# A change to a kernel

A Trainium2 kernel in raw Bass. Each change is traced through the code before it is run; then its result is given, and at the end why.

## The inputs

The reference program's inputs, by name, type and shape:

~~~text
x: float32 [128, 128, 128]
adj: float32 [128, 128, 128]
L0_gnn_epsilon: float32 []
L0_gnn_W1: float32 [128, 512]
L0_gnn_b1: float32 [512]
L0_gnn_rms_weight: float32 [512]
L0_gnn_W2: float32 [512, 128]
L0_gnn_b2: float32 [128]
L0_ffn_gate_w: float32 [128, 16]
L0_ffn_gate_b: float32 [16]
L0_ffn_w1: float32 [16, 128, 256]
L0_ffn_b1: float32 [16, 256]
L0_ffn_w2: float32 [16, 256, 128]
L0_ffn_b2: float32 [16, 128]
L0_ffn_gamma: float32 [128]
L0_ffn_beta: float32 [128]
~~~

## The kernel

This version passes the check below. Parts that the changes do not touch are left out, as marked.

~~~python
import concourse.bass as bass
from concourse import mybir
from contextlib import ExitStack
P = 128
NB = 128
GB = 4
NG = NB // GB
D = 128
H = 512
HC = H // P
E = 16
TOPK = 2
F = 256
FC = F // P
TOK = NB * P
ROW = D + 4
TILE = 256
TH = TILE // P
CAP = TOK + TILE
NT = TOK * TOPK // TILE + E - 1
CAP_T = CAP // TILE
FIRST = 8
CUTS = tuple(range(4, 26, 3))
FULL_AT = 29
NS = len(CUTS) + 2
NQ = NS * E
WROW = F + FC * D + FC
SKIP = 1 << 20
RING = 3
RING2 = 6
LN_EPS = 1e-5
RMS_EPS = 1e-6
def gnn_moe(nc, x, adj_t, eps, w1, b1, rms_w, w2, b2, gate_w, gate_b, w_exp, b2_exp, gamma, beta, out):
    fp32, bf16, i32, u32 = mybir.dt.float32, mybir.dt.bfloat16, mybir.dt.int32, mybir.dt.uint32
    ALU, ACT, AX = mybir.AluOpType, mybir.ActivationFunctionType, mybir.AxisListType
    dispatched = nc.dram_tensor("dispatched", [(E + 1) * CAP, ROW], fp32, kind="Internal").ap()
    combined = nc.dram_tensor("combined", [TOK * TOPK, D], fp32, kind="Internal").ap()
    r_row = nc.dram_tensor("r_row", [RING, GB, P], fp32, kind="Internal").ap()
    b2_split = nc.dram_tensor("b2_split", [3, E * D], bf16, kind="Internal").ap()
    combined_by_node = combined.rearrange("(n b k) d -> n b k d", n=P, k=TOPK)
    ctx = ExitStack()
    with ctx:
        def sb(name, shape, dt=fp32):
            return ctx.enter_context(nc.sbuf_tensor(name, shape, dt))
        def sem(name):
            return ctx.enter_context(nc.semaphore(name))
        def ring_of(name, n):
            return [sem(f"{name}{k}") for k in range(n)]
# ... lines 49 to 52 left out
        before = sb("before", [P, P], bf16)
# ... lines 54 to 68 left out
        ln_eps = sb("ln_eps", [P, 1])
# ... lines 70 to 82 left out
        xs = sb("xs", [P, NB, D])
        adj_sb = sb("adj_sb", [P, RING, GB, P])
        bn = sb("bn", [P, 2, RING, GB, 3])
        msv = sb("msv", [P, RING, GB])
        sd = sb("sd", [P, 3, RING, GB])
        rs = sb("rs", [P, 3, RING, GB])
# ... lines 89 to 122 left out
        first_table = sb("first_table", [1, FIRST, 2], i32)
# ... lines 124 to 128 left out
        table = sb("table", [1, NT, 2], i32)
        pad_row = sb("pad_row", [1, E], i32)
        pad = sb("pad", [P, TH, ROW])
        tin = sb("tin", [P, RING2, TH, ROW])
        wts = sb("wts", [P, RING2, WROW])
        tut = sb("tut", [P, 2, TILE])
        hid = sb("hid", [P, 2, FC, TILE])
        tdest = sb("tdest", [P, RING2, TH], i32)
        share = sb("share", [P, 2, TH, TOPK])
        share_sum = sb("share_sum", [P, 2, TH])
        share_inv = sb("share_inv", [P, 2, TH])
        gate = sb("gate", [P, 2, TH])
        tout = sb("tout", [P, RING2, TH, D])
        moe = sb("moe", [P, RING, GB, TOPK, D])
        n3 = room[:, 0:RING * GB * D].rearrange("p (k j d) -> p k j d", k=RING, j=GB)
        g3 = xn
        o3 = agg[:].rearrange("p k (j d) -> p k j d", d=D)
        bank = [ctx.enter_context(nc.psum_tensor(f"bank{k}", [P, 512], fp32)) for k in range(8)]
        h_ps, agg_ps, out_ps, q_ps, misc_ps = bank[0:4], bank[4], bank[5], bank[6], bank[7]
        tut_ps, hid_ps, exp_ps = bank[0:2], bank[2:4], bank[4:6]
        y_ps = bank[0:RING]
        w1_in = sem("w1_in")
        eps_in = sem("eps_in")
        mid_in = sem("mid_in")
        late_in = sem("late_in")
        made = sem("made")
        ini = sem("ini")
# ... lines 156 to 219 left out
        tin_in = ring_of("tin_in", RING2)
        wts_in = ring_of("wts_in", RING2)
        t_tr = sem("t_tr")
        t_ut = sem("t_ut")
        t_h = sem("t_h")
        t_relu = sem("t_relu")
        t_exp = sem("t_exp")
        t_sum = sem("t_sum")
        t_inv = sem("t_inv")
        t_gate = sem("t_gate")
        t_o = sem("t_o")
        beta_in = sem("beta_in")
        t_out = sem("t_out")
        t_scat = ring_of("t_scat", RING2)
# ... lines 234 to 236 left out
        p_sd = sem("p_sd")
        p_rs = sem("p_rs")
# ... lines 239 to 243 left out
        def count(i, n, per=1, each=RING):
            return per * n if i is None else i * (per * each) + per * n
        def has(i, g, n=NG):
            return i is not None or 0 <= g < n
        def pipeline(eng, step, first, lead, turns, last, each=RING):
            for t in range(first, lead):
                step(None, t)
            with eng.Fori(0, turns) as i:
                for k in range(each):
                    step(i, lead + k)
            for t in range(lead + turns * each, last):
                step(None, t)
        P1 = (-7, 7, (NG - 7 - 7) // RING, NG + 3)
        P2 = (-1, 7, (NB - 2) // RING2, NT + 1)
        P3 = (-2, 7, (NG - 2 - 7) // RING, NG + 3)
        N_MADE = 6
        N_MADE2 = 16
        def pad_rows(r):
            return dispatched[bass.ds(r, TILE), :].rearrange("(p a) w -> p a w", a=TH)
        block = ctx.enter_context(nc.Block())
        @block.sync
        def _(sp):
            sp.dma_start(w1_sb[:], w1).then_inc(w1_in, 16)
            sp.dma_start(b1_sb[:], b1).then_inc(w1_in, 16)
            def step(i, t):
                g = t + 7
                if has(i, g):
                    k = g % RING
                    if g >= RING:
                        sp.wait_ge(bn_done[0], count(i, g - RING + 1))
                    b = count(i, g, GB)
                    sp.dma_start(xs[:, bass.ds(b, GB), :], x[:, bass.ds(b, GB), :]).then_inc(x_in[k], 16)
                g = t + 5
                if has(i, g):
                    k = g % RING
                    if g >= RING:
                        sp.wait_ge(agg_done, count(i, g - RING + 1))
                    sp.dma_start(adj_sb[:, k], adj_t[:, bass.ds(count(i, g, GB), GB), :]).then_inc(adj_in[k], 16)
                g = t + 1
                if has(i, g):
                    k = g % RING
                    sp.wait_ge(rb_out, count(i, g + 1))
                    sp.dma_start(r_row[k], rms_r[:, k, :]).then_inc(r_moved[k], 16)
                    sp.wait_ge(r_moved[k], count(i, g // RING + 1, 16, 1))
                    sp.dma_start(rms_b[:, k], r_row[k].rearrange("j n -> (j n)").partition_broadcast(P))\
                        .then_inc(rb_in[k], 16)
                if i is None and t == -5:
                    sp.dma_start(w2_sb[:], w2).then_inc(mid_in, 16)
            pipeline(sp, step, *P1)
            sp.wait_ge(b2_cut, 1)
            sp.dma_start(b2_split.rearrange("k (e d) -> e k d", d=D), b2e_part[:]).then_inc(b2_moved, 16)
            sp.wait_ge(b2_moved, 16)
            sp.dma_start(b2e[:], b2_split).then_inc(b2_in, 16)
            sp.wait_ge(made2, N_MADE2)
            sp.dma_start(pad_rows(E * CAP), pad[:]).then_inc(padded, 16)
            def tile_step(i, t, entries=table):
                n = t + 4
                if has(i, n, NT):
                    k = n % RING2
                    at = count(i, n, 1, RING2)
                    _, (r, w) = nc.values_load_multi_w_load_instructions(
                        entries[0:1, bass.ds(at, 1), :].rearrange("p t q -> p (t q)"),
                        engines=[mybir.EngineType.SP], min_val=0, max_val=E * CAP)
                    w = nc.s_assert_within(w, 0, (E - 1) * P)
                    if n >= RING2:
                        sp.wait_ge(t_out, count(i, n - RING2 + 1, 1, RING2))
                    sp.dma_start(tin[:, k], dispatched[bass.ds(r, TILE), :].rearrange("(a p) w -> p a w", p=P))\
                        .then_inc(tin_in[k], 16)
                    sp.dma_start(wts[:, k], w_exp[bass.ds(w, P), :]).then_inc(wts_in[k], 16)
            sp.wait_ge(first_done, 1)
            for k in range(RING):
                sp.wait_ge(scattered[k], 16 * GB * TOPK * len(range(k, FULL_AT, RING)))
            for n in range(RING2):
                tile_step(None, n - 4, first_table)
            sp.wait_ge(pad_done, 1)
            _, starts = nc.values_load_multi_w_load_instructions(
                pad_row[0:1, 0:E // 2], engines=[mybir.EngineType.SP], min_val=0, max_val=E * CAP)
            for r in starts:
                sp.dma_start(pad_rows(r), pad[:]).then_inc(padded, 16)
            for n in range(RING2, FIRST):
                tile_step(None, n - 4, first_table)
            sp.wait_ge(padded, 16 * (E + 1))
            sp.wait_ge(table_done, 1)
            for k in range(RING):
                sp.wait_ge(scattered[k], 16 * GB * TOPK * len(range(k, NG, RING)))
            pipeline(sp, tile_step, FIRST - 4, FIRST - 4, (NT - FIRST) // RING2, NT, RING2)
            for k in range(RING2):
                sp.wait_ge(t_scat[k], 16 * TH * len(range(k, NT, RING2)))
            def post_step(i, t):
                g = t + 2
                if has(i, g):
                    k = g % RING
                    if g >= RING:
                        sp.wait_ge(p_y, count(i, g - RING + 1))
                    sp.dma_start(moe[:, k], combined_by_node[:, bass.ds(count(i, g, GB), GB)])\
                        .then_inc(moe_in[k], 16)
                g = t - 3
                if has(i, g):
                    k = g % RING
                    sp.wait_ge(p_o, count(i, g + 1))
                    sp.dma_start(out[:, bass.ds(count(i, g, GB), GB), :], o3[:, k]).then_inc(stored[k], 16)
            pipeline(sp, post_step, *P3)
            for k in range(RING):
                sp.wait_ge(stored[k], 16 * len(range(k, NG, RING)))
        @block.gpsimd
        def _(pool):
            nc.gpsimd.memset(ident[:], 0.0).then_inc(ini, 1)
            nc.gpsimd.memset(ln_eps[:], LN_EPS).then_inc(made, 1)
            nc.gpsimd.memset(ln_eps4[:], 4 * LN_EPS).then_inc(made, 1)
            nc.gpsimd.memset(rms_eps[:], RMS_EPS).then_inc(made, 1)
            nc.gpsimd.memset(ones_f[:], 1.0).then_inc(made, 1)
            pool.wait_ge(ini, 1)
            nc.gpsimd.affine_select(out=ident[:], in_=ident[:], compare_op=ALU.not_equal, fill=1.0, base=0,
                                    pattern=[[-1, P]], channel_multiplier=1).then_inc(made, 1)
            nc.gpsimd.memset(ones_b[:], 1.0).then_inc(made, 1)
            nc.gpsimd.memset(before[:], 1.0).then_inc(ini2, 1)
            nc.gpsimd.memset(rows[:], 0.0).then_inc(ini2, 1)
            nc.gpsimd.memset(pad[:], 0.0).then_inc(ini2, 1)
            nc.gpsimd.memset(carry[:, 0], 0.0).then_inc(made2, 1)
            nc.gpsimd.iota(iota_e[:], pattern=[[1, E]], base=0, channel_multiplier=0).then_inc(made2, 1)
            nc.gpsimd.iota(base_i[:], pattern=[[CAP, E]], base=0, channel_multiplier=0).then_inc(made2, 1)
            nc.gpsimd.iota(iota_ti[:], pattern=[[P, 2]], base=0, channel_multiplier=1).then_inc(made2, 1)
            pool.wait_ge(ini2, 3)
            nc.gpsimd.affine_select(out=before[:], in_=before[:], compare_op=ALU.is_gt, fill=0.0, base=0,
                                    pattern=[[1, P]], channel_multiplier=-1).then_inc(made2, 1)
            for values, full, back in ((cap_t[:], CAP_T, (1 - E) * CAP_T), (jump[:, 1], 1, 1 - E)):
                nc.gpsimd.memset(values[:, :, 0:E - 1], float(full)).then_inc(made2, 1)
                nc.gpsimd.memset(values[:, 0:NS - 1, E - 1:E], float(back)).then_inc(made2, 1)
                nc.gpsimd.memset(values[:, NS - 1:NS, E - 1:E], float(full)).then_inc(made2, 1)
            for k in range(RING):
                nc.gpsimd.iota(rows[:, k, :, :, D:D + 1].bitcast(i32).rearrange("p b c o -> p (b c) o"),
                               pattern=[[1, GB * TOPK], [1, 1]], base=(k - RING) * GB * TOPK,
                               channel_multiplier=NB * TOPK).then_inc(made2, 1)
            nc.gpsimd.iota(pad[:, :, D:D + 1].bitcast(i32), pattern=[[0, TH], [0, 1]], base=SKIP,
                           channel_multiplier=0).then_inc(made2, 1)
            nc.gpsimd.memset(hot[:], 0.0).then_inc(made2, 1)
            pool.wait_ge(made2, N_MADE2)
            def step(i, t):
                g = t - 3
                if has(i, g):
                    k = g % RING
                    pool.wait_ge(slot_done, count(i, g + 1))
                    pool.wait_ge(dest_done, count(i, g + 1))
                    pool.wait_ge(gap_done, count(i, g + 1))
                    pool.nop(nofuse=True)
                    for n in range(GB * TOPK):
                        nc.gpsimd.indirect_dma_start(
                            dispatched, bass.IndirectOffsetOnAxis(slot_i[:, k, n:n + 1], 0),
                            rows[:, k, n // TOPK, n % TOPK, :], None).then_inc(scattered[k], 16)
            pipeline(pool, step, *P1)
            def tile_step(i, t):
                n = t - 1
                if has(i, n, NT):
                    k = n % RING2
                    pool.wait_ge(t_out, count(i, n + 1, 1, RING2))
                    pool.nop(nofuse=True)
                    for a in range(TH):
                        nc.gpsimd.indirect_dma_start(
                            combined, bass.IndirectOffsetOnAxis(tdest[:, k, a:a + 1], 0),
                            tout[:, k, a, :], None, bounds_check=TOK * TOPK - 1, oob_is_err=False)\
                            .then_inc(t_scat[k], 16)
            pipeline(pool, tile_step, *P2, RING2)
        @block.tensor
        def _(pe):
            pe.wait_ge(w1_in, 32)
            pe.wait_ge(made, N_MADE)
            for c in range(HC):
                last = nc.tensor.transpose(h_ps[0][:, c * P:(c + 1) * P], w1_sb[:, c * P:(c + 1) * P], ident[:])
            last.then_inc(gram_tr, 1)
            pe.wait_ge(gram_ev, 3)
            for c in range(HC):
                nc.tensor.matmul(h_ps[1][:, 0:D], w1t_sb[:, c, :], w1t_sb[:, c, :],
                                 start=(c == 0), stop=(c == HC - 1))
            for c in range(HC):
# ... lines 418 to 422 left out
            def step(i, t):
                def hidden(c):
                    if t >= 1:
                        pe.wait_ge(z_done, count(i, HC * (t - 1) + c + 1, 1, RING * HC))
                    nc.tensor.matmul(h_ps[c][:, :], w1_sb[:, c * P:(c + 1) * P], agg[:, t % RING],
                                     start=True, stop=True).then_inc(h_done, 1)
                def out_layer(g, graphs):
                    for j in graphs:
                        for c in range(HC):
                            last = nc.tensor.matmul(out_ps[:, j * D:(j + 1) * D],
                                                    work[:, g % RING, c, j * P:(j + 1) * P], w2_sb[:, c, :],
                                                    start=(c == 0), stop=(c == HC - 1))
                    return last
# ... lines 436 to 467 left out
                if has(i, g):
                    k = g % RING
                    pe.wait_ge(rs_done[2], count(i, g + 1))
                    if has(i, g + 1):
                        pe.wait_ge(agg_out, count(i, g + 2))
                    nc.tensor.transpose(agg_ps[0:GB, 0:P], rs[:, 2, k, :], ident[:]).then_inc(rb_done, 1)
                g = t + 2
                if has(i, g):
# ... lines 476 to 525 left out
                if i is None and t == NG - 1:
                    pe.wait_ge(hist_done, NS - 1)
                    pe.wait_ge(ms_out, NG)
                    for j in range(GB):
                        last = nc.tensor.matmul(q_ps[:, 0:(NS - 1) * E].rearrange("p (s e) -> p s e", e=E), ones_b[:],
                                                hist[:, :, j, :], start=(j == 0), stop=(j == GB - 1))
                    last.then_inc(past_done, 1)
            pipeline(pe, step, *P1)
            pe.wait_ge(carry_done, NG)
            pe.wait_ge(slote_done, NG)
            pe.wait_ge(ms_out, NG)
            for j in range(GB):
                last = nc.tensor.matmul(misc_ps[:, 0:E], ones_b[:], carry[:, NG % RING, j, :],
                                        start=(j == 0), stop=(j == GB - 1))
            last.then_inc(tot_done, 1)
            pe.wait_ge(cols_done, 1)
            for q in range(2):
                for half in range(2):
                    last = nc.tensor.transpose(q_ps[0:1, (2 * q + half) * P:(2 * q + half + 1) * P],
                                               t_c[:, q, half:half + 1], ident[:])
            last.then_inc(rows_done, 1)
            def tile_step(i, t):
                n = t - 1
                if has(i, n, NT):
                    e = pe.value_load(table[0:1, bass.ds(count(i, n, 1, RING2), 1), 1], min_val=0,
                                      max_val=(E - 1) * D)
                n = t + 1
                if has(i, n, NT):
                    k = n % RING2
                    pe.wait_ge(tin_in[k], count(i, n // RING2 + 1, 16, 1))
                    if n >= 2:
                        pe.wait_ge(t_ut, count(i, n - 1, 1, RING2))
                    for a in range(TH):
                        last = nc.tensor.transpose(tut_ps[n % 2][:, a * P:(a + 1) * P], tin[:, k, a, 0:D],
                                                   ident[:])
                    last.then_inc(t_tr, 1)
                n = t
                if has(i, n, NT):
                    k = n % RING2
                    pe.wait_ge(wts_in[k], count(i, n // RING2 + 1, 16, 1))
                    pe.wait_ge(t_ut, count(i, n + 1, 1, RING2))
                    if n >= 2:
                        pe.wait_ge(t_relu, count(i, n - 1, 1, RING2))
                    for c in range(FC):
                        last = nc.tensor.matmul(hid_ps[n % 2][:, c * TILE:(c + 1) * TILE],
                                                wts[:, k, c * P:(c + 1) * P], tut[:, n % 2, :],
                                                start=True, stop=True)
                    last.then_inc(t_h, 1)
                n = t - 1
                if has(i, n, NT):
                    k = n % RING2
                    pe.wait_ge(t_relu, count(i, n + 1, 1, RING2))
                    if n >= 2:
                        pe.wait_ge(t_out, count(i, n - 1, 1, RING2))
                    nc.tensor.matmul(exp_ps[n % 2][:, 0:TH * D].rearrange("p (a d) -> p a d", d=D), ones_b[0:3, :],
                                     b2e[0:3, bass.ds(e, D)].unsqueeze(1).broadcast_to([3, TH, D]),
                                     start=True, stop=False)
                    for a in range(TH):
                        for c in range(FC):
                            last = nc.tensor.matmul(exp_ps[n % 2][:, a * D:(a + 1) * D],
                                                    hid[:, n % 2, c, a * P:(a + 1) * P],
                                                    wts[:, k, F + c * D:F + (c + 1) * D],
                                                    start=False, stop=(a == TH - 1 and c == FC - 1))
                    last.then_inc(t_o, 1)
            pe.wait_ge(x1_done, NG)
            pe.wait_ge(table_done, 1)
            pe.wait_ge(b2_in, 16)
            pipeline(pe, tile_step, *P2, RING2)
            def post_step(i, t):
                g = t
                if has(i, g):
                    k = g % RING
                    pe.wait_ge(moe_in[k], count(i, g // RING + 1, 16, 1))
                    if g >= RING:
                        pe.wait_ge(p_n, count(i, g - RING + 1))
                    nc.tensor.matmul(y_ps[k][:, :], ident[:], moe[:, k, :, 0, :], start=True, stop=False)
                    nc.tensor.matmul(y_ps[k][:, :], ident[:], moe[:, k, :, 1, :], start=False, stop=True)\
                        .then_inc(p_y, 1)
            pipeline(pe, post_step, *P3)
        @block.scalar
        def _(act):
            act.dma_start(eps_sb[:], eps.partition_broadcast(P)).then_inc(eps_in, 16)
            act.dma_start(rms_sb[:], rms_w).then_inc(eps_in, 16)
            act.dma_start(gw_sb[:], gate_w).then_inc(mid_in, 16)
            act.dma_start(b2_sb[:], b2.partition_broadcast(P)).then_inc(mid_in, 16)
# ... lines 611 to 616 left out
            def step(i, t):
                g = t + 3
                if has(i, g):
                    act.wait_ge(bn_done[0], count(i, g + 1))
                    nc.scalar.activation(sd[:, 0, g % RING, :], bn[:, 0, g % RING, :, 2], ACT.Sqrt,
                                         bias=ln_eps[:, 0:1], scale=1.0 / D).then_inc(sd_done[0], 1)
                g = t - 2
                if has(i, g):
                    act.wait_ge(bn_done[1], count(i, g + 1))
                    nc.scalar.activation(sd[:, 1, g % RING, :], bn[:, 1, g % RING, :, 2], ACT.Sqrt,
                                         bias=ln_eps4[:, 0:1], scale=4.0 / D).then_inc(sd_done[1], 1)
                g = t + 1
                if has(i, g):
                    act.wait_ge(ms_out, count(i, g + 1))
                    nc.scalar.activation(sd[:, 2, g % RING, :], msv[:, g % RING], ACT.Sqrt, bias=rms_eps[:, 0:1],
                                         scale=1.0 / H).then_inc(sd_done[2], 1)
                g = t + 2
                if has(i, g):
# ... lines 635 to 675 left out
                if has(i, g):
                    for c in range(HC):
                        act.wait_ge(z_done, count(i, HC * g + c + 1, 1, RING * HC))
                        z = work[:, g % RING, c, :]
                        nc.scalar.activation(z, z, ACT.Silu, scale=rms_sb[:, c:c + 1]).then_inc(s_done, 1)
            pipeline(act, step, *P1)
            act.wait_ge(pad_done, 1)
            _, starts = nc.values_load_multi_w_load_instructions(
                pad_row[0:1, E // 2:E], engines=[mybir.EngineType.Activation], min_val=0, max_val=E * CAP)
            for r in starts:
                act.dma_start(pad_rows(r), pad[:]).then_inc(padded, 16)
            def tile_step(i, t):
                n = t
                if has(i, n, NT):
                    k = n % RING2
                    if n >= 2:
                        act.wait_ge(t_o, count(i, n - 1, 1, RING2))
                    act.wait_ge(t_h, count(i, n + 1, 1, RING2))
                    for c in range(FC):
                        last = nc.scalar.activation(
                            hid[:, n % 2, c, :], hid_ps[n % 2][:, c * TILE:(c + 1) * TILE], ACT.Relu,
                            bias=wts[:, k, F + FC * D + c:F + FC * D + c + 1], scale=2.0)
                    last.then_inc(t_relu, 1)
                    if n >= 2:
                        act.wait_ge(t_gate, count(i, n - 1, 1, RING2))
                    nc.scalar.activation(share[:, n % 2], tin[:, k, :, D + 1:D + 1 + TOPK], ACT.Exp)\
                        .then_inc(t_exp, 1)
            pipeline(act, tile_step, *P2, RING2)
            def post_step(i, t):
                g = t - 1
                if has(i, g):
                    k = g % RING
                    if g >= RING:
                        act.wait_ge(p_g, count(i, g - RING + 1))
                    act.wait_ge(p_nb, count(i, g + 1))
                    act.nop(nofuse=True)
                    for j in range(GB):
                        last = nc.scalar.activation(n3[:, k, j, :], y_ps[k][:, j * D:(j + 1) * D], ACT.Identity,
                                                    bias=nb[:, 0, k, j:j + 1], scale=rs[:, 0, k, j:j + 1])
                    last.then_inc(p_n, 1)
                g = t
                if has(i, g):
                    k = g % RING
                    act.wait_ge(p_bn, count(i, g + 1))
                    nc.scalar.activation(sd[:, 0, k, :], bn[:, 0, k, :, 2], ACT.Sqrt, bias=ln_eps[:, 0:1],
                                         scale=1.0 / D)\
                        .then_inc(p_sd, 1)
            pipeline(act, post_step, *P3)
        @block.vector
        def _(dve):
            n = [0]
            def link(ins):
                n[0] += 1
                ins.then_inc(tab, 1)
                dve.wait_ge(tab, n[0])
            def setup_gram():
# ... lines 732 to 737 left out
                dve.wait_ge(eps_in, 32)
                nc.vector.tensor_scalar(eps_ident[:], ident[:], eps_sb[:, 0:1], None, ALU.mult)\
                    .then_inc(eps_made, 1)
                dve.wait_ge(gram_mm, 1)
                nc.vector.tensor_copy(gram[:], h_ps[1][:, 0:D]).then_inc(gram_out, 1)
                nc.vector.tensor_scalar(cross[:], h_ps[2][:, 0:1], 2.0, None, ALU.mult).then_inc(gram_out, 1)
                nc.vector.tensor_copy(b1_norm[:], h_ps[3][:, 0:1]).then_inc(gram_out, 1)
                dve.wait_ge(eps_made, 1)
                dve.wait_ge(gram_out, 3)
            def setup_out():
                dve.wait_ge(mid_in, 16 * 4)
                nc.vector.tensor_scalar(gw2_sb[:], gw_sb[:], 2.0, None, ALU.mult).then_inc(gw2_made, 1)
            def setup_tiles():
                dve.wait_ge(made2, N_MADE2)
                dve.wait_ge(late_in, 16 * 3)
                link(nc.vector.tensor_copy(base_e[:], base_i[:]))
                link(nc.vector.tensor_copy(iota_t[:], iota_ti[:]))
                link(nc.vector.tensor_copy(iota_ef[:], iota_e[:]))
                link(nc.vector.tensor_copy(b2e_part[:, 0], b2e_sb[:]))
                link(nc.vector.tensor_tensor(b2e_rest[:, 0], b2e_sb[:], b2e_part[:, 0], ALU.subtract))
                link(nc.vector.tensor_copy(b2e_part[:, 1], b2e_rest[:, 0]))
                link(nc.vector.tensor_tensor(b2e_rest[:, 1], b2e_rest[:, 0], b2e_part[:, 1], ALU.subtract))
                nc.vector.tensor_copy(b2e_part[:, 2], b2e_rest[:, 1]).then_inc(b2_cut, 1)
            def tiles_of(totals, s, n, more):
                link(nc.vector.tensor_scalar(nt_i[:, 0, s:s + n, :], totals, float(more), None, ALU.add))
                link(nc.vector.tensor_single_scalar(nt_i[:, 1, s:s + n, :], nt_i[:, 0, s:s + n, :],
                                                    TILE.bit_length() - 1, op=ALU.arith_shift_right))
            def running_sum(s, n):
                for step in range(4):
                    a, b = run[:, step % 2, s:s + n, :], run[:, (step + 1) % 2, s:s + n, :]
                    link(nc.vector.tensor_tensor(b[:, :, E // 2:], a[:, :, E // 2:],
                                                 a[:, :, E // 2 - (1 << step):E // 2 + E - (1 << step)], ALU.add))
            flat = lambda a: a.rearrange("p s e -> p (s e)")
            def segments(s, n):
                link(nc.vector.tensor_tensor(run[:, 0, s:s + n, E // 2:], upto_t[:, s + 1:s + 1 + n, :],
                                             upto_t[:, s:s + n, :], ALU.subtract))
                running_sum(s, n)
                link(nc.vector.tensor_tensor(end_t[:, s:s + n, :], run[:, 0, s:s + n, E // 2:],
                                             sum_t[:, s:s + n].unsqueeze(2).broadcast_to([P, n, E]), ALU.add))
                link(nc.vector.tensor_tensor(flat(jump[:, 0, s:s + n]), flat(upto_t[:])[:, s * E + 1:(s + n) * E + 1],
                                             flat(upto_t[:])[:, (s + 1) * E:(s + n + 1) * E], ALU.subtract))
                link(nc.vector.tensor_tensor(jump[:, 0, s:s + n], jump[:, 0, s:s + n], cap_t[:, s:s + n], ALU.add))
# ... lines 780 to 806 left out
            def pair_statistics(ln, k, q, rows_of_two):
                return nc.vector.bn_stats(bn[:, ln, k, 2 * q:2 * q + 2, :].rearrange("p j s -> p (j s)"),
                                          rows_of_two.rearrange("p j d -> p d j"))
            def statistics(ln, i, g):
                for q in range(GB // 2):
                    last = pair_statistics(ln, g % RING, q, xs[:, bass.ds(count(i, g, GB) + 2 * q, 2), :])
                last.then_inc(bn_done[ln], 1)
            def scales(kind, i, g):
                k = g % RING
                dve.wait_ge(sd_done[kind], count(i, g + 1))
                nc.vector.reciprocal(rs[:, kind, k], sd[:, kind, k]).then_inc(rs_done[kind], 1)
            def offset(ln, i, g):
                k = g % RING
                dve.wait_ge(rs_done[ln], count(i, g + 1))
                nc.vector.scalar_tensor_tensor(out=nb[:, ln, k], in0=bn[:, ln, k, :, 1], scalar=-1.0,
                                               in1=rs[:, ln, k], op0=ALU.mult, op1=ALU.mult)\
                    .then_inc(nb_done[ln], 1)
# ... lines 824 to 964 left out
            link(nc.vector.tensor_tensor(t_r[:], t_s[:, 0], iota_t[:], ALU.add))
            link(nc.vector.tensor_scalar(t_c[:, 0], t_r[:], float(TILE), float(E * CAP), ALU.mult, ALU.min))
            nc.vector.tensor_scalar(t_c[:, 1], t_s[:, 1], float(E - 1), float(P), ALU.min, ALU.mult)\
                .then_inc(cols_done, 1)
            dve.wait_ge(rows_done, 1)
            nc.vector.tensor_copy(table[:].rearrange("p t q -> p q t"), q_ps[0:1, :].rearrange("p (q t) -> p q t", q=2)[:, :, 0:NT])\
                .then_inc(table_done, 1)
            dve.wait_ge(u_done, NG)
            def tile_step(i, t):
                n = t + 1
                if has(i, n, NT):
                    dve.wait_ge(t_tr, count(i, n + 1, 1, RING2))
                    if n >= 2:
                        dve.wait_ge(t_h, count(i, n - 1, 1, RING2))
                    nc.vector.tensor_copy(tut[:, n % 2, :], tut_ps[n % 2][:, 0:TILE]).then_inc(t_ut, 1)
                n = t - 1
                if has(i, n, NT):
                    k = n % RING2
                    dve.wait_ge(t_exp, count(i, n + 1, 1, RING2))
                    nc.vector.tensor_tensor(share_sum[:, n % 2], share[:, n % 2, :, 0], share[:, n % 2, :, 1],
                                            ALU.add).then_inc(t_sum, 1)
                    dve.wait_ge(t_sum, count(i, n + 1, 1, RING2))
                    nc.vector.reciprocal(share_inv[:, n % 2], share_sum[:, n % 2]).then_inc(t_inv, 1)
                b = t - 7
                if has(i, b, NB):
                    row = xs[:, bass.ds(count(i, b, 1, RING2), 1), :].rearrange("p o d -> p (o d)")
                    nc.vector.tensor_tensor(row, row, beta_sb[:], ALU.add).then_inc(beta_in, 1)
                if has(i, n, NT):
                    dve.wait_ge(t_inv, count(i, n + 1, 1, RING2))
                    nc.vector.tensor_tensor(gate[:, n % 2], share[:, n % 2, :, 0], share_inv[:, n % 2], ALU.mult)\
                        .then_inc(t_gate, 1)
                    if n >= RING2:
                        dve.wait_ge(t_scat[k], count(i, n // RING2, 16 * TH, 1))
                    nc.vector.tensor_copy(tdest[:, k], tin[:, k, :, D:D + 1].bitcast(i32)
                                          .rearrange("p a o -> p (a o)"))
                    dve.wait_ge(t_o, count(i, n + 1, 1, RING2))
                    dve.wait_ge(t_gate, count(i, n + 1, 1, RING2))
                    for a in range(TH):
                        last = nc.vector.scalar_tensor_tensor(
                            out=tout[:, k, a, :], in0=exp_ps[n % 2][:, a * D:(a + 1) * D],
                            scalar=gate[:, n % 2, a:a + 1], in1=tin[:, k, a, 0:D], op0=ALU.mult, op1=ALU.add)
                    last.then_inc(t_out, 1)
            pipeline(dve, tile_step, *P2, RING2)
            dve.wait_ge(beta_in, NB)
            def post_step(i, t):
                g = t - 1
                if has(i, g):
                    k = g % RING
                    dve.wait_ge(p_sd, count(i, g + 1))
                    nc.vector.reciprocal(rs[:, 0, k], sd[:, 0, k, :]).then_inc(p_rs, 1)
                g = t - 1
                if has(i, g):
                    k = g % RING
                    dve.wait_ge(p_rs, count(i, g + 1))
                    nc.vector.scalar_tensor_tensor(out=nb[:, 0, k], in0=bn[:, 0, k, :, 1], scalar=-1.0,
                                                   in1=rs[:, 0, k], op0=ALU.mult, op1=ALU.mult)\
                        .then_inc(p_nb, 1)
                g = t
                if has(i, g):
                    k = g % RING
                    dve.wait_ge(p_y, count(i, g + 1))
                    dve.nop(nofuse=True)
                    for q in range(GB // 2):
                        last = pair_statistics(0, k, q, y_ps[k][:, 2 * q * D:2 * (q + 1) * D]
                                               .rearrange("p (j d) -> p j d", j=2))
                    last.then_inc(p_bn, 1)
                g = t - 2
                if has(i, g):
                    k = g % RING
                    dve.wait_ge(p_n, count(i, g + 1))
                    nc.vector.tensor_tensor(g3[:, k], n3[:, k],
                                            gamma_sb[:, :].unsqueeze(1).broadcast_to([P, GB, D]), ALU.mult)\
                        .then_inc(p_g, 1)
                g = t - 2
                if has(i, g):
                    k = g % RING
                    if g >= RING:
                        dve.wait_ge(stored[k], count(i, g // RING, 16, 1))
                    dve.wait_ge(p_g, count(i, g + 1))
                    nc.vector.tensor_tensor(o3[:, k], g3[:, k], xs[:, bass.ds(count(i, g, GB), GB), :], ALU.add)\
                        .then_inc(p_o, 1)
            pipeline(dve, post_step, *P3)
def kernel(**inputs):
    import numpy as np
    import concourse.bacc as bacc
    from concourse.bass_utils import run_bass_kernel_spmd
    a = {k: np.asarray(v) for k, v in inputs.items()}
    col = lambda v, n: np.ascontiguousarray(v.reshape(n, P).T)
    w_exp = np.concatenate([
        a["L0_ffn_w1"],
        a["L0_ffn_w2"].reshape(E, FC, P, D).transpose(0, 2, 1, 3).reshape(E, P, FC * D),
        a["L0_ffn_b1"].reshape(E, FC, P).transpose(0, 2, 1),
    ], axis=2).reshape(E * P, WROW)
    arrays = {
        "x": a["x"].transpose(1, 0, 2),
        "adj_t": a["adj"].transpose(2, 0, 1),
        "eps": a["L0_gnn_epsilon"].reshape(1),
        "w1": a["L0_gnn_W1"], "b1": col(a["L0_gnn_b1"], HC), "rms_w": col(a["L0_gnn_rms_weight"], HC),
        "w2": a["L0_gnn_W2"].reshape(HC, P, D).transpose(1, 0, 2), "b2": a["L0_gnn_b2"],
        "gate_w": a["L0_ffn_gate_w"], "gate_b": a["L0_ffn_gate_b"],
        "w_exp": w_exp, "b2_exp": a["L0_ffn_b2"], "gamma": a["L0_ffn_gamma"], "beta": a["L0_ffn_beta"],
    }
    arrays = {k: np.ascontiguousarray(v) for k, v in arrays.items()}
    nc = bacc.Bacc("TRN2", target_bir_lowering=False, num_devices=1)
    args = [nc.dram_tensor(f"in_{k}", v.shape, mybir.dt.from_np(v.dtype), kind="ExternalInput").ap()
            for k, v in arrays.items()]
    out = nc.dram_tensor("out_0", (P, NB, D), mybir.dt.float32, kind="ExternalOutput").ap()
    gnn_moe(nc, *args, out)
    r = run_bass_kernel_spmd(nc, [{f"in_{k}": v for k, v in arrays.items()}], core_ids=[0])
    return np.ascontiguousarray(r.results[0]["out_0"].transpose(1, 0, 2))
~~~

## The check

Each version is built for the chip and then run in the instruction-level simulator with its race detector on. The run must end, and the outputs must be finite and agree with the reference within bounds. A version can fail by a data race, a semaphore race, a deadlock, NaN or inf, wrong values, a read of memory that it has not written, or a refusal by the build. The simulator fills memory that was never written with NaN and refuses most reads of bytes that still belong to an earlier tile.

## Change 1, to the kernel above

~~~diff
--- before.py
+++ after.py
@@ -17,17 +17,20 @@
 TILE = 256
 TH = TILE // P
 CAP = TOK + TILE
+RING = 3
+RING2 = 6
 NT = TOK * TOPK // TILE + E - 1
 CAP_T = CAP // TILE
 FIRST = 8
 CUTS = tuple(range(4, 26, 3))
 FULL_AT = 29
 NS = len(CUTS) + 2
+MIX_FROM = 43
+MIX_TURNS = 5
+MIXED = RING * (3 + MIX_TURNS)
 NQ = NS * E
 WROW = F + FC * D + FC
 SKIP = 1 << 20
-RING = 3
-RING2 = 6
 LN_EPS = 1e-5
 RMS_EPS = 1e-6
 def gnn_moe(nc, x, adj_t, eps, w1, b1, rms_w, w2, b2, gate_w, gate_b, w_exp, b2_exp, gamma, beta, out):
@@ -145,8 +148,8 @@
         o3 = agg[:].rearrange("p k (j d) -> p k j d", d=D)
         bank = [ctx.enter_context(nc.psum_tensor(f"bank{k}", [P, 512], fp32)) for k in range(8)]
         h_ps, agg_ps, out_ps, q_ps, misc_ps = bank[0:4], bank[4], bank[5], bank[6], bank[7]
-        tut_ps, hid_ps, exp_ps = bank[0:2], bank[2:4], bank[4:6]
-        y_ps = bank[0:RING]
+        tut_ps, hid_ps, exp_ps = bank[0], bank[2:4], bank[4:6]
+        y_ps = (bank[1], bank[6], bank[7])
         w1_in = sem("w1_in")
         eps_in = sem("eps_in")
         mid_in = sem("mid_in")
@@ -255,7 +258,23 @@
                 step(None, t)
         P1 = (-7, 7, (NG - 7 - 7) // RING, NG + 3)
         P2 = (-1, 7, (NB - 2) // RING2, NT + 1)
-        P3 = (-2, 7, (NG - 2 - 7) // RING, NG + 3)
+        def tiles_and_groups(eng, tile_step, post_step, first):
+            def mixed(i, t, g):
+                for k in range(RING * GB):
+                    tile_step(i, t + k, 2)
+                    if k % GB == GB - 1:
+                        post_step(i, g + k // GB)
+            pipeline(eng, tile_step, first, 7, (MIX_FROM - 7) // RING2, MIX_FROM, RING2)
+            span = RING * GB
+            mixed(None, MIX_FROM, -2)
+            mixed(None, MIX_FROM + span, RING - 2)
+            with eng.Fori(0, MIX_TURNS) as i:
+                mixed(i, MIX_FROM + 2 * span, 2 * RING - 2)
+            mixed(None, MIX_FROM + (2 + MIX_TURNS) * span, (2 + MIX_TURNS) * RING - 2)
+            for t in range(MIX_FROM + (3 + MIX_TURNS) * span, NT + 1):
+                tile_step(None, t)
+            for t in range(MIXED - 2, NG + 3):
+                post_step(None, t)
         N_MADE = 6
         N_MADE2 = 16
         def pad_rows(r):
@@ -296,17 +315,17 @@
             sp.dma_start(b2e[:], b2_split).then_inc(b2_in, 16)
             sp.wait_ge(made2, N_MADE2)
             sp.dma_start(pad_rows(E * CAP), pad[:]).then_inc(padded, 16)
-            def tile_step(i, t, entries=table):
+            def tile_step(i, t, m=1, entries=table):
                 n = t + 4
                 if has(i, n, NT):
                     k = n % RING2
-                    at = count(i, n, 1, RING2)
+                    at = count(i, n, 1, RING2 * m)
                     _, (r, w) = nc.values_load_multi_w_load_instructions(
                         entries[0:1, bass.ds(at, 1), :].rearrange("p t q -> p (t q)"),
                         engines=[mybir.EngineType.SP], min_val=0, max_val=E * CAP)
                     w = nc.s_assert_within(w, 0, (E - 1) * P)
                     if n >= RING2:
-                        sp.wait_ge(t_out, count(i, n - RING2 + 1, 1, RING2))
+                        sp.wait_ge(t_out, count(i, n - RING2 + 1, 1, RING2 * m))
                     sp.dma_start(tin[:, k], dispatched[bass.ds(r, TILE), :].rearrange("(a p) w -> p a w", p=P))\
                         .then_inc(tin_in[k], 16)
                     sp.dma_start(wts[:, k], w_exp[bass.ds(w, P), :]).then_inc(wts_in[k], 16)
@@ -314,27 +333,30 @@
             for k in range(RING):
                 sp.wait_ge(scattered[k], 16 * GB * TOPK * len(range(k, FULL_AT, RING)))
             for n in range(RING2):
-                tile_step(None, n - 4, first_table)
+                tile_step(None, n - 4, entries=first_table)
             sp.wait_ge(pad_done, 1)
             _, starts = nc.values_load_multi_w_load_instructions(
                 pad_row[0:1, 0:E // 2], engines=[mybir.EngineType.SP], min_val=0, max_val=E * CAP)
             for r in starts:
                 sp.dma_start(pad_rows(r), pad[:]).then_inc(padded, 16)
             for n in range(RING2, FIRST):
-                tile_step(None, n - 4, first_table)
+                tile_step(None, n - 4, entries=first_table)
             sp.wait_ge(padded, 16 * (E + 1))
             sp.wait_ge(table_done, 1)
             for k in range(RING):
                 sp.wait_ge(scattered[k], 16 * GB * TOPK * len(range(k, NG, RING)))
-            pipeline(sp, tile_step, FIRST - 4, FIRST - 4, (NT - FIRST) // RING2, NT, RING2)
-            for k in range(RING2):
-                sp.wait_ge(t_scat[k], 16 * TH * len(range(k, NT, RING2)))
             def post_step(i, t):
                 g = t + 2
                 if has(i, g):
                     k = g % RING
                     if g >= RING:
                         sp.wait_ge(p_y, count(i, g - RING + 1))
+                    if i is None and g == MIXED:
+                        for q in range(RING2):
+                            sp.wait_ge(t_scat[q], 16 * TH * len(range(q, NT, RING2)))
+                    elif g < MIXED:
+                        tiles = GB * (g // RING * RING + CUTS[0]) + E - 1 + FIRST
+                        sp.wait_ge(t_out, count(i, tiles + RING2, 1, RING * GB))
                     sp.dma_start(moe[:, k], combined_by_node[:, bass.ds(count(i, g, GB), GB)])\
                         .then_inc(moe_in[k], 16)
                 g = t - 3
@@ -342,7 +364,7 @@
                     k = g % RING
                     sp.wait_ge(p_o, count(i, g + 1))
                     sp.dma_start(out[:, bass.ds(count(i, g, GB), GB), :], o3[:, k]).then_inc(stored[k], 16)
-            pipeline(sp, post_step, *P3)
+            tiles_and_groups(sp, tile_step, post_step, FIRST - 4)
             for k in range(RING):
                 sp.wait_ge(stored[k], 16 * len(range(k, NG, RING)))
         @block.gpsimd
@@ -391,11 +413,11 @@
                             dispatched, bass.IndirectOffsetOnAxis(slot_i[:, k, n:n + 1], 0),
                             rows[:, k, n // TOPK, n % TOPK, :], None).then_inc(scattered[k], 16)
             pipeline(pool, step, *P1)
-            def tile_step(i, t):
+            def tile_step(i, t, m=1):
                 n = t - 1
                 if has(i, n, NT):
                     k = n % RING2
-                    pool.wait_ge(t_out, count(i, n + 1, 1, RING2))
+                    pool.wait_ge(t_out, count(i, n + 1, 1, RING2 * m))
                     pool.nop(nofuse=True)
                     for a in range(TH):
                         nc.gpsimd.indirect_dma_start(
@@ -544,28 +566,28 @@
                     last = nc.tensor.transpose(q_ps[0:1, (2 * q + half) * P:(2 * q + half + 1) * P],
                                                t_c[:, q, half:half + 1], ident[:])
             last.then_inc(rows_done, 1)
-            def tile_step(i, t):
+            def tile_step(i, t, m=1):
                 n = t - 1
                 if has(i, n, NT):
-                    e = pe.value_load(table[0:1, bass.ds(count(i, n, 1, RING2), 1), 1], min_val=0,
+                    e = pe.value_load(table[0:1, bass.ds(count(i, n, 1, RING2 * m), 1), 1], min_val=0,
                                       max_val=(E - 1) * D)
                 n = t + 1
                 if has(i, n, NT):
                     k = n % RING2
-                    pe.wait_ge(tin_in[k], count(i, n // RING2 + 1, 16, 1))
-                    if n >= 2:
-                        pe.wait_ge(t_ut, count(i, n - 1, 1, RING2))
+                    pe.wait_ge(tin_in[k], count(i, n // RING2 + 1, 16, m))
+                    if n >= 1:
+                        pe.wait_ge(t_ut, count(i, n, 1, RING2 * m))
                     for a in range(TH):
-                        last = nc.tensor.transpose(tut_ps[n % 2][:, a * P:(a + 1) * P], tin[:, k, a, 0:D],
+                        last = nc.tensor.transpose(tut_ps[:, a * P:(a + 1) * P], tin[:, k, a, 0:D],
                                                    ident[:])
                     last.then_inc(t_tr, 1)
                 n = t
                 if has(i, n, NT):
                     k = n % RING2
-                    pe.wait_ge(wts_in[k], count(i, n // RING2 + 1, 16, 1))
-                    pe.wait_ge(t_ut, count(i, n + 1, 1, RING2))
+                    pe.wait_ge(wts_in[k], count(i, n // RING2 + 1, 16, m))
+                    pe.wait_ge(t_ut, count(i, n + 1, 1, RING2 * m))
                     if n >= 2:
-                        pe.wait_ge(t_relu, count(i, n - 1, 1, RING2))
+                        pe.wait_ge(t_relu, count(i, n - 1, 1, RING2 * m))
                     for c in range(FC):
                         last = nc.tensor.matmul(hid_ps[n % 2][:, c * TILE:(c + 1) * TILE],
                                                 wts[:, k, c * P:(c + 1) * P], tut[:, n % 2, :],
@@ -574,9 +596,9 @@
                 n = t - 1
                 if has(i, n, NT):
                     k = n % RING2
-                    pe.wait_ge(t_relu, count(i, n + 1, 1, RING2))
+                    pe.wait_ge(t_relu, count(i, n + 1, 1, RING2 * m))
                     if n >= 2:
-                        pe.wait_ge(t_out, count(i, n - 1, 1, RING2))
+                        pe.wait_ge(t_out, count(i, n - 1, 1, RING2 * m))
                     nc.tensor.matmul(exp_ps[n % 2][:, 0:TH * D].rearrange("p (a d) -> p a d", d=D), ones_b[0:3, :],
                                      b2e[0:3, bass.ds(e, D)].unsqueeze(1).broadcast_to([3, TH, D]),
                                      start=True, stop=False)
@@ -590,7 +612,6 @@
             pe.wait_ge(x1_done, NG)
             pe.wait_ge(table_done, 1)
             pe.wait_ge(b2_in, 16)
-            pipeline(pe, tile_step, *P2, RING2)
             def post_step(i, t):
                 g = t
                 if has(i, g):
@@ -601,7 +622,7 @@
                     nc.tensor.matmul(y_ps[k][:, :], ident[:], moe[:, k, :, 0, :], start=True, stop=False)
                     nc.tensor.matmul(y_ps[k][:, :], ident[:], moe[:, k, :, 1, :], start=False, stop=True)\
                         .then_inc(p_y, 1)
-            pipeline(pe, post_step, *P3)
+            tiles_and_groups(pe, tile_step, post_step, -1)
         @block.scalar
         def _(act):
             act.dma_start(eps_sb[:], eps.partition_broadcast(P)).then_inc(eps_in, 16)
@@ -684,23 +705,22 @@
                 pad_row[0:1, E // 2:E], engines=[mybir.EngineType.Activation], min_val=0, max_val=E * CAP)
             for r in starts:
                 act.dma_start(pad_rows(r), pad[:]).then_inc(padded, 16)
-            def tile_step(i, t):
+            def tile_step(i, t, m=1):
                 n = t
                 if has(i, n, NT):
                     k = n % RING2
                     if n >= 2:
-                        act.wait_ge(t_o, count(i, n - 1, 1, RING2))
-                    act.wait_ge(t_h, count(i, n + 1, 1, RING2))
+                        act.wait_ge(t_o, count(i, n - 1, 1, RING2 * m))
+                    act.wait_ge(t_h, count(i, n + 1, 1, RING2 * m))
                     for c in range(FC):
                         last = nc.scalar.activation(
                             hid[:, n % 2, c, :], hid_ps[n % 2][:, c * TILE:(c + 1) * TILE], ACT.Relu,
                             bias=wts[:, k, F + FC * D + c:F + FC * D + c + 1], scale=2.0)
                     last.then_inc(t_relu, 1)
                     if n >= 2:
-                        act.wait_ge(t_gate, count(i, n - 1, 1, RING2))
+                        act.wait_ge(t_gate, count(i, n - 1, 1, RING2 * m))
                     nc.scalar.activation(share[:, n % 2], tin[:, k, :, D + 1:D + 1 + TOPK], ACT.Exp)\
                         .then_inc(t_exp, 1)
-            pipeline(act, tile_step, *P2, RING2)
             def post_step(i, t):
                 g = t - 1
                 if has(i, g):
@@ -717,10 +737,11 @@
                 if has(i, g):
                     k = g % RING
                     act.wait_ge(p_bn, count(i, g + 1))
-                    nc.scalar.activation(sd[:, 0, k, :], bn[:, 0, k, :, 2], ACT.Sqrt, bias=ln_eps[:, 0:1],
-                                         scale=1.0 / D)\
-                        .then_inc(p_sd, 1)
-            pipeline(act, post_step, *P3)
+                    nc.scalar.activation(sd[:, 0, k, :], bn[:, 0, k, :, 2], ACT.Ln, bias=ln_eps[:, 0:1],
+                                         scale=1.0 / D).then_inc(p_sd, 1)
+                    act.wait_ge(p_sd, count(i, g + 1))
+                    nc.scalar.activation(rs[:, 0, k, :], sd[:, 0, k, :], ACT.Exp, scale=-0.5).then_inc(p_rs, 1)
+            tiles_and_groups(act, tile_step, post_step, -1)
         @block.vector
         def _(dve):
             n = [0]
@@ -970,48 +991,41 @@
             nc.vector.tensor_copy(table[:].rearrange("p t q -> p q t"), q_ps[0:1, :].rearrange("p (q t) -> p q t", q=2)[:, :, 0:NT])\
                 .then_inc(table_done, 1)
             dve.wait_ge(u_done, NG)
-            def tile_step(i, t):
+            def tile_step(i, t, m=1):
                 n = t + 1
                 if has(i, n, NT):
-                    dve.wait_ge(t_tr, count(i, n + 1, 1, RING2))
+                    dve.wait_ge(t_tr, count(i, n + 1, 1, RING2 * m))
                     if n >= 2:
-                        dve.wait_ge(t_h, count(i, n - 1, 1, RING2))
-                    nc.vector.tensor_copy(tut[:, n % 2, :], tut_ps[n % 2][:, 0:TILE]).then_inc(t_ut, 1)
+                        dve.wait_ge(t_h, count(i, n - 1, 1, RING2 * m))
+                    nc.vector.tensor_copy(tut[:, n % 2, :], tut_ps[:, 0:TILE]).then_inc(t_ut, 1)
                 n = t - 1
                 if has(i, n, NT):
                     k = n % RING2
-                    dve.wait_ge(t_exp, count(i, n + 1, 1, RING2))
+                    dve.wait_ge(t_exp, count(i, n + 1, 1, RING2 * m))
                     nc.vector.tensor_tensor(share_sum[:, n % 2], share[:, n % 2, :, 0], share[:, n % 2, :, 1],
                                             ALU.add).then_inc(t_sum, 1)
-                    dve.wait_ge(t_sum, count(i, n + 1, 1, RING2))
+                    dve.wait_ge(t_sum, count(i, n + 1, 1, RING2 * m))
                     nc.vector.reciprocal(share_inv[:, n % 2], share_sum[:, n % 2]).then_inc(t_inv, 1)
                 b = t - 7
                 if has(i, b, NB):
-                    row = xs[:, bass.ds(count(i, b, 1, RING2), 1), :].rearrange("p o d -> p (o d)")
+                    row = xs[:, bass.ds(count(i, b, 1, RING2 * m), 1), :].rearrange("p o d -> p (o d)")
                     nc.vector.tensor_tensor(row, row, beta_sb[:], ALU.add).then_inc(beta_in, 1)
                 if has(i, n, NT):
-                    dve.wait_ge(t_inv, count(i, n + 1, 1, RING2))
+                    dve.wait_ge(t_inv, count(i, n + 1, 1, RING2 * m))
                     nc.vector.tensor_tensor(gate[:, n % 2], share[:, n % 2, :, 0], share_inv[:, n % 2], ALU.mult)\
                         .then_inc(t_gate, 1)
                     if n >= RING2:
-                        dve.wait_ge(t_scat[k], count(i, n // RING2, 16 * TH, 1))
+                        dve.wait_ge(t_scat[k], count(i, n // RING2, 16 * TH, m))
                     nc.vector.tensor_copy(tdest[:, k], tin[:, k, :, D:D + 1].bitcast(i32)
                                           .rearrange("p a o -> p (a o)"))
-                    dve.wait_ge(t_o, count(i, n + 1, 1, RING2))
-                    dve.wait_ge(t_gate, count(i, n + 1, 1, RING2))
+                    dve.wait_ge(t_o, count(i, n + 1, 1, RING2 * m))
+                    dve.wait_ge(t_gate, count(i, n + 1, 1, RING2 * m))
                     for a in range(TH):
                         last = nc.vector.scalar_tensor_tensor(
                             out=tout[:, k, a, :], in0=exp_ps[n % 2][:, a * D:(a + 1) * D],
                             scalar=gate[:, n % 2, a:a + 1], in1=tin[:, k, a, 0:D], op0=ALU.mult, op1=ALU.add)
                     last.then_inc(t_out, 1)
-            pipeline(dve, tile_step, *P2, RING2)
-            dve.wait_ge(beta_in, NB)
             def post_step(i, t):
-                g = t - 1
-                if has(i, g):
-                    k = g % RING
-                    dve.wait_ge(p_sd, count(i, g + 1))
-                    nc.vector.reciprocal(rs[:, 0, k], sd[:, 0, k, :]).then_inc(p_rs, 1)
                 g = t - 1
                 if has(i, g):
                     k = g % RING
@@ -1041,9 +1055,10 @@
                     if g >= RING:
                         dve.wait_ge(stored[k], count(i, g // RING, 16, 1))
                     dve.wait_ge(p_g, count(i, g + 1))
+                    dve.wait_ge(beta_in, count(i, g + 1, GB))
                     nc.vector.tensor_tensor(o3[:, k], g3[:, k], xs[:, bass.ds(count(i, g, GB), GB), :], ALU.add)\
                         .then_inc(p_o, 1)
-            pipeline(dve, post_step, *P3)
+            tiles_and_groups(dve, tile_step, post_step, -1)
 def kernel(**inputs):
     import numpy as np
     import concourse.bacc as bacc
~~~

### Trace

1. Diff in order.
 - Constants: RING and RING2 move up. MIX_FROM=43, MIX_TURNS=5, MIXED=3·8=24 are new.
 - PSUM: tut_ps becomes bank 0 alone. y_ps becomes banks 1, 6, 7.
 - Driver: P3 is replaced by tiles_and_groups, which runs 12 tile steps and 3 post steps per mixed trip.
 - SP: tile_step gains m, entries becomes a keyword, and the t_scat drain moves to g == MIXED. Earlier groups wait on t_out.
 - Pool: gains m only.
 - PE: m, a single tut bank with a wait of t_ut on n, and the post pipeline merged.
 - ACT: m, and Sqrt becomes Ln then Exp, which writes rs[:, 0] and increments p_rs.
 - DVE: m, the reciprocal is removed, a beta_in wait per group is added, and the post pipeline is merged.

2. Trip arithmetic. NT = 128+15 = 143. The plain part has (43-7)//6 = 6 turns, so t runs from 7 to 42. Mixed blocks start at 43 and 55, the Fori covers 67..126, one more block covers 127..138, and plain steps cover 139..143. Post steps are -2..0, 1..3, then Fori with static t=4,5,6 over five trips (real 4..18), then 19..21, then 22..34. No step is skipped or repeated. SP starts at t=4 (n=8) after n=0..7 by hand. Pool keeps P2: 7+126=133, then up to 143.

3. Does m=2 give the right counts? `count(i, n // RING2 + 1, 16, m)` adds 32 per trip of 12 tiles, which is two loads per slot. `count(i, n // RING2, 16 * TH, m)` adds 64, two tiles of two scatters. Slot n % 6 and parity n % 2 are unchanged by a step of 12. The counts agree.

4. Is the single tut bank safe? PE writes tile n after `pe.wait_ge(t_ut, count(i, n, ...))`, so the copy of n-1 has finished. DVE's copy of tile t sits in its step t-1 and needs t_tr = t+1, given by PE step t-1, and t_h = t-1, given by PE step t-2. PE step t then proceeds, with no cycle.

5. Banks 1, 6 and 7 for y_ps. Bank 6 is last read by the table copy, and PE waits on table_done. Bank 7's totals feed the work that precedes it, since PE waits on cols_done before the row transposes. Bank 1 was h_ps[1]; its consumers precede the x1_done chain as far as printed. None of the three overlaps tile banks 0, 2, 3, 4 and 5. Reuse among groups is held by the p_n wait.

6. Can a moe load pass a scatter in flight? For g=0..2, tiles = 4·4+15+8 = 39 and the wait is t_out ≥ 45. DVE's tile 44 comes after waits on t_scat for tile 38 and, for the other slots, tiles 33..37. The Trainium skill warns that DMA completion needs the full increment; those waits ask for 32 per tile, so tiles 0..38 have landed. For static g=6 the value is 63+6=69, plus 12 per trip. At g=23 it is 129 ≤ 143. That 4·cut+15 tiles contain every pair of the groups before the cut depends on segment code partly left out; CUTS 4, 7, ..., 25 match the formula, and nothing printed contradicts it.

7. Does that wait deadlock? SP reaches post g=0 after t=46, having issued loads through n=50. Tile 44 is therefore loaded, and DVE finishes it in step 45, before its own post step. In general SP at T=46+12m needs tile 44+12m and has loaded 50+12m. PE's post t needs moe group t, issued at SP post t-2. It progresses.

8. ACT change. Ln writes sd, `act.wait_ge(p_sd, ...)` orders the read, Exp with scale -0.5 gives (var+eps)^-0.5, and p_rs follows. DVE's offset waits on p_rs. ACT's Identity waits on p_nb, which follows p_rs. Overwriting rs slot k for g: DVE's read for g-3 is covered by the earlier p_nb wait, and ACT's own read by p_n, then p_y, then p_bn. All reads of bn end before its next write. Values stay within normal range for the tables.

9. beta. `count(i, g + 1, GB)` gives 12i+4(g+1). At post t=-2+j, DVE has done b ≤ 39+4j and needs only 4(j-3) increments, so it is met and ordered.

10. Static guards in the new Fori. A guard such as `if g >= RING` is a Python test on the value at i=0. The former pipeline entered its loop at t=7, where every g is large enough. The new loop enters at t = 2·RING-2 = 4. SP moe: g = 6, 7, 8, guarded. PE: g = 4, 5, 6, guarded. ACT: g = t-1 = 3, 4, 5, guarded. DVE output: g = t-2 = 2, 3, 4. For g=2 the test is false, so `dve.wait_ge(stored[k], ...)` is never emitted in that body position.

11. What does this leave open? At i=0 group 2 writes o3[:, 2] for the first time, which needs no wait. At i=1 the same instruction handles group 5 and rewrites o3[:, 2]. SP's `dma_start(out[...], o3[:, k])` for group 2 reads that slot and signals only stored[2].

12. Does another line order them? DVE before group 5 has waited on stored[0] ≥ 16 (group 3) and stored[1] ≥ 16 (group 4), which cover the stores of groups 0 and 1. SP waits on stored only at the very end, so no SP-fed semaphore (moe_in, tin_in) carries the completion of group 2's store. The skill's DMA page says issue order on one queue does not order completion, and only the semaphore does. p_g and beta_in come from DVE itself. Nothing orders the read of o3[:, 2] before the write. The same holds at i=2, 3, 4 for groups 8, 11, 14. Group 17, at the unrolled t=19, does wait.

13. Remaining places: n3 and g3 slots. ACT's n3 write waits on p_g. DVE's g3 write waits on p_n, which follows ACT's wait on p_nb, and DVE gives that p_nb after its own earlier read of the g3 slot, with SP not touching g3.

14. Weighing: counts, banks and progress hold. The fault is the stored[2] wait dropped by a compile-time guard. Twelve tiles separate the store from the rewrite, so values would probably survive, but the accesses to o3 slot 2 are unordered on every schedule and the race detector should report them. The forecast is a data race on agg's memory between the output store and DVE's add.

Verdict before the run: it fails with a data race (chance of passing: 6 in 100).

### Result

The version passed the check. It also gave the right result on a Trainium2 chip.

## Why change 1 passed

A near version failed with a data race:

~~~text
PsumBankConflict: PSUM bank conflict (core 0): DVE READ(bank0) and the earlier PE WRITE(bank0) both use PSUM bank 0, partitions 0-31, and nothing orders them: the earlier instruction is PE instruction #1501 and engine DVE is only synchronized with PE instructions through #1499.
Prior Instruction I-4805 :  PE Matmult out=[dt.float32@bank0_set+384:[[512, 128], [1, 128]]] in=[dt.float32@ident_set:[[128, 128], [1, 128]], dt.float32@tin_set+396:[[1584, 128], [1, 128]]] start_tensor_calc=True stop_tensor_calc=True is_transpose=True tile_size=(128, 128) tile_position=(0, 0)  update:S[t_tr]++1
[cut]
~~~

From that version to this one:

~~~diff
--- before.py
+++ after.py
@@ -149,5 +149,5 @@
         bank = [ctx.enter_context(nc.psum_tensor(f"bank{k}", [P, 512], fp32)) for k in range(8)]
         h_ps, agg_ps, out_ps, q_ps, misc_ps = bank[0:4], bank[4], bank[5], bank[6], bank[7]
-        tut_ps, hid_ps, exp_ps = (bank[0][:, 0:TILE], bank[0][:, TILE:]), bank[2:4], bank[4:6]
+        tut_ps, hid_ps, exp_ps = bank[0], bank[2:4], bank[4:6]
         y_ps = (bank[1], bank[6], bank[7])
         w1_in = sem("w1_in")
@@ -576,8 +576,8 @@
                     k = n % RING2
                     pe.wait_ge(tin_in[k], count(i, n // RING2 + 1, 16, m))
-                    if n >= 2:
-                        pe.wait_ge(t_ut, count(i, n - 1, 1, RING2 * m))
+                    if n >= 1:
+                        pe.wait_ge(t_ut, count(i, n, 1, RING2 * m))
                     for a in range(TH):
-                        last = nc.tensor.transpose(tut_ps[n % 2][:, a * P:(a + 1) * P], tin[:, k, a, 0:D],
+                        last = nc.tensor.transpose(tut_ps[:, a * P:(a + 1) * P], tin[:, k, a, 0:D],
                                                    ident[:])
                     last.then_inc(t_tr, 1)
@@ -998,5 +998,5 @@
                     if n >= 2:
                         dve.wait_ge(t_h, count(i, n - 1, 1, RING2 * m))
-                    nc.vector.tensor_copy(tut[:, n % 2, :], tut_ps[n % 2][:, 0:TILE]).then_inc(t_ut, 1)
+                    nc.vector.tensor_copy(tut[:, n % 2, :], tut_ps[:, 0:TILE]).then_inc(t_ut, 1)
                 n = t - 1
                 if has(i, n, NT):
~~~

The near version put both transpose buffers in bank 0 and kept a wait for `t_ut` at `n - 1`. PE could then write tile n while DVE still copied tile n-1 from the other half. The message fits: the unsynchronized PE write is at `bank0_set+384`, the second transpose of an odd tile. It reads `tin_set+396`, slot 1, a = 1. The DVE read is likely the preceding even tile's copy. Here `if n >= 1: pe.wait_ge(t_ut, count(i, n, 1, RING2 * m))` makes that copy finish first, and DVE's wait on `t_tr` orders the other direction. The deciding rule, in the message and the Trainium skill's PSUM page, goes by bank and quadrant, not bytes.

The missing `stored[2]` wait is covered indirectly. SP issues group 2's store at post 5, T=74. DVE rewrites that slot at post 7, T=82, after `t_tr` for tile 83. PE transposed tile 83 only after `tin_in` for a load that SP issued at T=79. Store and load each span 128 partitions, hence 16 engines. The skill's DMA page says each engine's semaphore increment lands only after its earlier writes. That the detector credits the same chain is likely; no message shows it.

The trace in hindsight. Step 12 went wrong: "no SP-fed semaphore (moe_in, tin_in) carries the completion of group 2's store." It took the page's warning about issue order as covering every later DMA. The warning's example is a later transfer on fewer engines. Here `tin[:, k]` and `o3[:, k]` both have 128 partitions outermost, so the full `tin_in` count covers all sixteen engines used by the store. The path SP load, `tin_in`, PE, `t_tr`, DVE was printed. Counting T for group 2's store (74), the load of tile 83 (79) and group 5's rewrite (82) would have shown it; the last such rewrite, group 14 at T=118, likewise follows `t_tr` for tile 119, loaded at T=115 after group 11's store at T=110.

Step 14's "unordered on every schedule" falls with it. Its "Twelve tiles separate the store from the rewrite" is also wrong: the store is issued at T=74 and the rewrite comes at T=82, eight tile steps later; twelve is the distance between DVE's two writes of the slot, at T=70 and T=82. Steps 10 and 11 were right that the guard drops a direct wait. Step 4 correctly closed the bank risk, though it did not name the shared-bank conflict that a looser count would cause.

To carry over. When a compile-time guard in a merged loop drops a DMA wait, trace later full-count waits on the same issuing queue, and their engine counts, before calling a race. When two buffers are folded into one PSUM bank and share a quadrant, order the previous tile's read and the next write if they are on different engines, as the `t_ut` wait on `n` does here.
